# A change to a kernel

A Trainium2 kernel in raw Bass. Each change is traced through the code before it is run; then its result is given, and at the end why.

## The inputs

From the reference program:

~~~python
kernel_name = 'mk_gnn_resnorm_d1_gnn_r8_4d5555'
~~~

The reference program's inputs, by name, type and shape:

~~~text
x: float32 [12500, 128]
src: int32 [200000]
dst: int32 [200000]
edge_type_9: int32 [200000]
L0_gnn_W_msg: float32 [128, 128]
L0_gnn_b_msg: float32 [128]
L0_gnn_edge_embed: float32 [9, 128]
L0_gnn_W_ih: float32 [384, 128]
L0_gnn_W_hh: float32 [384, 128]
L0_gnn_b_ih: float32 [384]
L0_gnn_b_hh: float32 [384]
~~~

## The kernel

This version passes the check below. Parts that the changes do not touch are left out, as marked.

~~~python
import math
import concourse.bass as bass
from concourse import mybir
from contextlib import ExitStack
N, H, E, NT = 12500, 128, 200000, 9
P = 128
G = 4
TILES = 1564
ND = 3072
BN = 256
FB = 128
RUN = 16
NQ = ND // FB
CB0 = ND // BN
MOST = 4
HI = 98
HC = NT + HI
TAIL = N - (HI - 1) * P
SPREAD = math.sqrt(E * math.sqrt(ND / N) * (1 - math.sqrt(ND / N)))
T0 = int((E * math.sqrt(ND / N) - 4.5 * SPREAD) // (G * P)) * G
TC = int((E * math.sqrt(ND / N) + 4.5 * SPREAD) // P) + 2
NG = TILES - T0
GROUPS = NG // G
EP = TILES * P
W = 96
NB = 3
RING = 17
OB = 4
KB = 3 * OB
ROUNDS = TILES // RING
GP = 256
R = 4 * BN
NBLK = (N + BN - 1) // BN
ACC = N + 100
DUMP = N
TW = (G - 1) * NT + P + 1
EPS = 1e-5
MARGIN = 100.0
PARTS = 49
XU = 4
UNITS = -(-HI // XU)
PRE = 22
PER = 2
LEAD = 4
REST = 4
AHEAD = 3
SWITCH = 22
FIRST = 4
STEPS = (3, 4)
SHIFT = 3
TURN_AT = (15, 18)
XS = 3 * HI * H // 2
BW = HC * FB // 2
F32 = mybir.dt.float32
BF16 = mybir.dt.bfloat16
F16 = mybir.dt.float16
I32 = mybir.dt.int32
U16 = mybir.dt.uint16
ALU = mybir.AluOpType
ACT = mybir.ActivationFunctionType
AX = mybir.AxisListType.X
ET = mybir.EngineType
def place(rank):
    return N * (rank / E) ** 2
def width(g):
    r = min(E, T0 * P + 512 * (g + 1))
    nodes = 512 * 2.0 * N * r / (E * E)
    return min(W, 4 * math.ceil((nodes + 7.0 * math.sqrt(512.0) * nodes / 512 + 4) / 4))
def tiles_for(n, m):
    mean = E * (math.sqrt((n + m) / N) - math.sqrt(n / N))
    return math.ceil((mean + 5.5 * math.sqrt(mean) + 1) / P)
def windows_of(run):
    out, n = [], run * RUN
    while n < (run + 1) * RUN:
        m = max([1] + [k for k in range(2, MOST + 1) if n % RUN + k <= RUN and tiles_for(n, k) == 1])
        out.append((n, m, tiles_for(n, m)))
        n += m
    return out
def even_blocks():
    work = {r: sum(t for _, _, t in windows_of(r)) for r in range(ND // RUN)}
    blocks = [[] for _ in range(NQ)]
    for r in sorted(work, key=lambda r: -work[r]):
        room = [b for b in blocks if len(b) < FB // RUN]
        min(room, key=lambda b: sum(work[k] for k in b)).append(r)
    blocks.sort(key=lambda b: sum(work[k] for k in b))
    return [r for b in blocks[:1] + blocks[:0:-1] for r in b]
RUNS = even_blocks()
NODES = [r * RUN + k for r in RUNS for k in range(RUN)]
PLACE = {n: i for i, n in enumerate(NODES)}
DS = [(n, m, k, tiles) for r in RUNS for n, m, tiles in windows_of(r) for k in range(tiles)]
SLOTS_N = len(DS)
J = -(-SLOTS_N // P)
PIECES = [(0, 4), (4, 8), (8, J)]
TURNS = [(a, min(a + 4, J)) for a in range(0, J, 4)]
BANKS = ND // MOST
def pieces(e):
    n, m, _, _ = DS[e]
    out, d = [], 0
    while d < m:
        b, held = divmod(PLACE[n] + d, MOST)
        w = min(m - d, MOST - held)
        out.append((b, held, d, w))
        d += w
    return out
BANK_LAST = {b: e for e in range(SLOTS_N) for b, _, _, _ in pieces(e)}
def slot_table():
    thr = [float(n) for n, _, _, _ in DS] + [0.0] * (J * P - SLOTS_N)
    off = [float(P * k) for _, _, k, _ in DS] + [0.0] * (J * P - SLOTS_N)
    end = [float(n + m) if k == t - 1 else -1.0 for n, m, k, t in DS] + [-1.0] * (J * P - SLOTS_N)
    keys = [n * HC for n in thr]
    return [[t[j * P + p] for t in (thr, off, end, keys) for j in range(J)] for p in range(P)]
STAGES = ("hh", "ms", "ih", "rz", "t2", "th", "yt", "turn", "bn", "sd", "ln")
SLOTS = (("hh", "ms"), ("ih", "rz"), ("t2", "th", "zero"), ("yt",), (), (), (), ("turn",), ("bn",), ("sd", "ln"))
def dense_units():
    units = []
    for q in range(NQ + 1):
        own = [("B", i) for i, d in enumerate(DS) if PLACE[d[0]] // FB == q]
        parts = [("F", q - 1, f) for f in range(PARTS)] if q else []
        dve = sum(0.33 + 0.026 * DS[u[1]][1] for u in own)
        pe = sum(0.03 + 0.045 * DS[u[1]][1] for u in own) + 0.35 * len(parts)
        mixed = sorted([((k + 0.5) / len(own), u) for k, u in enumerate(own)] +
                       [((k + 0.5) / PARTS, u) for k, u in enumerate(parts)])
        span = max(dve / 0.67, pe / 0.70)
        units += [(span / len(mixed), u) for _, u in mixed]
        if q:
            units.append((0.0, ("C", q - 1)))
    return units
def schedule():
    units = dense_units()
    total = sum(w for w, _ in units)
    items, lb, ub, low, clear = [], [], [], ND, ND + R
    first, main = list(range(CB0)), list(range(CB0, NBLK))
    done, spent, active, late, added = 0, 0.0, [], None, 0
    def pick(g, top):
        if first and added >= 2 * (first[0] + 1):
            return first.pop(0)
        if main and (g >= GROUPS or top - MARGIN >= BN * (main[0] + 1)):
            return main.pop(0)
        return None
    def step(g, top):
        nonlocal done, low, clear
        out = []
        for a in list(active):
            slot = a.pop(0)
            for it in slot:
                if it[0] == "zero":
                    clear = max(clear, BN * (it[2] + 1) + R)
            out += slot
            if not a:
                active.remove(a)
        if late is None:
            free = not active
        else:
            free = len(active) < 2 and (not active or len(SLOTS) - len(active[-1]) >= SHIFT - 1)
        b = pick(g, top) if free else None
        if b is not None:
            slots = [[(s, done, b) for s in slot if s != "zero" or b >= CB0] for slot in SLOTS]
            if b >= CB0:
                low = BN * (b + 1)
                if b + 1 < NBLK and (BN * (b + 1) - ND) % R == 0:
                    slots[4].append(("wrap", b + 1))
            done += 1
            active.append(slots)
        return out
    x = PRE
    for g in range(GROUPS):
        ub.append(float(clear - W))
        top = place(min(E, T0 * P + 512 * (g + 1)))
        assert top + MARGIN < clear - W
        chunks = [[("G", g)]]
        for _ in range(PER):
            if x < UNITS + 2:
                chunks.append([("X", x)])
                x += 1
        if not units and late is None and not first:
            late = done
        n = STEPS[late is not None]
        outs = [step(g, place(T0 * P + 512 * g)) for _ in range(n)]
        lb.append(float(low))
        while units and g >= LEAD and spent <= total * (g - LEAD) / (GROUPS - REST - LEAD):
            if units[0][1][0] == "F" and x < UNITS + 2:
                break
            w, u = units.pop(0)
            spent += w
            chunks.append([u])
            if u[0] == "C":
                added += 1
        chunks[min(1, len(chunks) - 1)].append(("GA", g))
        for c in range(n):
            chunks[max(min(1, len(chunks) - 1), (len(chunks) * c) // n)].extend(outs[c])
        for c in chunks:
            items += c
    assert not units and x == UNITS + 2
    items.append(("end",))
    if late is None:
        late = done
    while active or first or main:
        items += step(GROUPS, N)
    return items, lb, ub, late
ITEMS, LB, UB, LATE = schedule()
WG = [width(g) for g in range(GROUPS)]
ORDER = [it[2] for it in ITEMS if it[0] == "hh"]
POS = {b: i for i, b in enumerate(ORDER)}
STORES = [BN // RUN if b < CB0 else 1 for b in ORDER]
def stored(i):
    return 16 * sum(STORES[:i + 1])
def updates_before():
    n, start, out = 0, 0, {}
    for it in ITEMS:
        if it[0] in ("G", "end"):
            start = n
        if it[0] == "hh":
            out[("sums", it[1])] = start
        out[it] = n
        if it[0] == "wrap":
            start = n + 2
        n += {"GA": 1, "zero": 1, "wrap": 2}.get(it[0], 0)
    return out
BEFORE = updates_before()
def wing(i, slow):
    return 0 if slow or i < LATE else (i - LATE + 1) % 2
def before(i, slow):
    j = i - 1
    while j >= 0 and wing(j, slow) != wing(i, slow):
        j -= 1
    return j + 1
def gnn_kernel(nc, x, xT, srcT, dstT, typT, dstG, dstC, dstS, dstB, rec, srcA, typA, dstE, low, table,
               wmT, bmsg, emb, wihT, whhT, bih, bhh, out):
    ctx = ExitStack()
    with ctx:
        def sb(name, shape, dt=F32):
            return ctx.enter_context(nc.sbuf_tensor(name, shape, dt))
        def pb(name, shape):
            return ctx.enter_context(nc.psum_tensor(name, shape, F32))
        def sem(name):
            return ctx.enter_context(nc.semaphore(name))
# ... lines 237 to 247 left out
        def early(n):
            at[0] += n
            assert at[0] <= BW
            return bw[0][:, at[0] - n:at[0]]
        pre = bw[0][:, 0:2 * J * P].bitcast(F16).rearrange("p (c j e) -> p c j e", c=4, j=J)
# ... lines 253 to 316 left out
        x_d = nc.dram_tensor("x_split", (N, 3 * H), BF16, kind="Internal").ap()
        g_d = nc.dram_tensor("g_scratch", (2 * GP,), F32, kind="Internal").ap()
        psb = pb("psb", [P, NB, 512])
# ... lines 320 to 327 left out
        names = ("s_idx s_gl s_dt s_tl s_lb s_w s_io s_id s_d s_mg s_sg s_bg s_fl s_tab s_dc s_so "
                 "s_blk s_ptr s_z s_bad s_sum s_prm s_tm s_te s_cp s_si s_st "
                 "s_used s_oh s_grp s_acc s_ok s_kd s_eb s_fd s_toh s_tr s_sl s_main "
                 "s_pm s_ms s_hh s_pg s_rz s_t2 s_n s_y s_pt s_mv s_sd s_ln s_xc s_p1 s_xe s_p2 s_xl s_xw s_nid s_o").split()
        S = {n: sem(n) for n in names}
        s_g = [sem(f"s_g{i}") for i in range(RING)]
        s_xd = [sem(f"s_xd{i}") for i in range(4)]
        s_fine = [sem(f"s_fine{i}") for i in range(len(PIECES))]
        s_rec = [sem(f"s_rec{i}") for i in range(len(PIECES))]
        s_x = [sem(f"s_x{i}") for i in range(2)]
        def xg32(slot):
            return xg[:, slot, 0:2 * H].bitcast(F32)
        def onehots(g):
            w = WG[g]
            f = ohs[:, g % AHEAD, 0:G * w]
            halves = f.bitcast(BF16).rearrange("p (g w k) -> p g w k", g=G, k=2)
            return f.rearrange("p (g w) -> p g w", g=G), halves[:, :, :, 1]
        def unit(u):
            return u * XU, min((u + 1) * XU, HI)
        def size(b):
            n = min(BN, N - b * BN)
            return b * BN, n, n // 2
        def read_flag(engine):
            return nc.values_load(flag[0:1, 0:1], engines=[engine], min_val=0, max_val=100,
                                  skip_runtime_bounds_check_because="a count of violated conditions")
        def store(sp, i):
            n0, n, q = size(ORDER[i])
            sp.wait_ge(S["s_ln"], i + 1)
            if ORDER[i] < CB0:
                for k in range(BN // RUN):
                    n, p = NODES[n0 + k * RUN], k * RUN // 2
                    sp.dma_start(out[n:n + RUN, :].rearrange("(p s) h -> p (s h)", s=2),
                                 yo[p:p + RUN // 2, :, :].rearrange("p s h -> p (s h)")).then_inc(S["s_o"], 16)
            else:
                sp.dma_start(out[n0:n0 + n, :].rearrange("(p s) h -> p (s h)", s=2),
                             yo[0:q, :, :].rearrange("p s h -> p (s h)")).then_inc(S["s_o"], 16)
        block = ctx.enter_context(nc.Block())
        @block.sync
        def _(sp):
            sp.dma_start(coarseI, dstC.partition_broadcast(P)).then_inc(S["s_dc"], 16)
            def load_x(u):
                if u >= 4:
                    sp.wait_ge(S["s_p1"], u - 3)
                h0, h1 = unit(u)
                full = min(h1, HI - 1)
                sp.dma_start(x1[:, u % 4, 0:(full - h0) * H].rearrange("p (h f) -> p h f", f=H),
                             x[h0 * P:full * P, :].rearrange("(h p) f -> p h f", p=P)).then_inc(s_xd[u % 4], 16)
                if full < h1:
                    sp.dma_start(x1[0:TAIL, u % 4, (full - h0) * H:(h1 - h0) * H],
                                 x[full * P:N, :]).then_inc(s_xd[u % 4], 16)
            load_x(0)
            load_x(1)
            sp.dma_start(gI[:, :, :], dstG).then_inc(S["s_gl"], 16)
            load_x(2)
            load_x(3)
            sp.dma_start(typI, typT).then_inc(S["s_tl"], 16)
            sp.dma_start(sortI, dstS).then_inc(S["s_so"], 16)
            sp.dma_start(dstI, dstT).then_inc(S["s_dt"], 16)
            sp.dma_start(lbF, low).then_inc(S["s_lb"], 16)
            for u in range(4, PRE):
                load_x(u)
            sp.wait_ge(S["s_fl"], 1)
            bad = read_flag(ET.SP)
            def split_out(u):
                h0, h1 = unit(u)
                full = min(h1, HI - 1)
                sp.wait_ge(S["s_xl"], u + 1)
                sp.dma_start(x_d[h0 * P:full * P, :].rearrange("(h p) f -> p h f", p=P),
                             xs[:, h0:full, :, :].rearrange("p h c f -> p h (c f)")).then_inc(S["s_xw"], 16)
                if full < h1:
                    sp.dma_start(x_d[full * P:N, :],
                                 xs[0:TAIL, full, :, :].rearrange("p c f -> p (c f)")).then_inc(S["s_xw"], 16)
            with sp.If(bad == 0):
                for u in range(UNITS + 5):
                    if PRE <= u < UNITS:
                        load_x(u)
                    if u >= 5:
                        split_out(u - 5)
            for i, b in enumerate(ORDER):
                n0, n, q = size(b)
                if i >= 2:
                    sp.wait_ge(S["s_y"], i - 1)
                sp.dma_start(xb[:, i % 2, 0:n], xT[:, n0:n0 + n]).then_inc(s_x[i % 2], 16)
                if i:
                    store(sp, i - 1)
            store(sp, NBLK - 1)
            sp.wait_ge(S["s_o"], stored(NBLK - 1))
        @block.gpsimd
        def _(pool):
            pool.iota(iota[:, :], [[1, MOST * HC]], base=0, channel_multiplier=0,
                      allow_small_or_imprecise_dtypes=True).then_inc(S["s_io"], 1)
            pool.memset(ident[:, :], 0.0).then_inc(S["s_id"], 1)
            pool.wait_ge(S["s_id"], 1)
            pool.affine_select(out=ident[:, :], in_=ident[:, :], compare_op=ALU.not_equal, fill=1.0,
                               base=0, pattern=[[-1, P]], channel_multiplier=1).then_inc(S["s_id"], 1)
            pool.memset(ring[:, :, :], 0.0).then_inc(S["s_z"], 1)
            pool.memset(tohb[:, :, :], 0.0).then_inc(S["s_z"], 1)
            pool.memset(sel[:, :], 0.0).then_inc(S["s_z"], 1)
            pool.wait_ge(S["s_z"], 3)
            pool.memset(sel[:, NT - 1:NT], 1.0).then_inc(S["s_z"], 1)
            pool.wait_ge(S["s_idx"], 16)
            def gather(p, split, idx=idx):
                if p >= RING:
                    pool.wait_ge(S["s_used"], p - RING + 1)
                pool.indirect_dma_start(
                    out=xg[:, p % RING, :] if split else xg32(p % RING), out_offset=None, in_=x_d if split else x,
                    in_offset=bass.IndirectOffsetOnAxis(ap=idx[:, p:p + 1], axis=0),
                ).then_inc(s_g[p % RING], 16)
            for p in range(FIRST):
                gather(p, False)
            for k, (j0, j1) in enumerate(PIECES):
                pool.wait_ge(S["s_blk"], k + 1)
                for j in range(j0, j1):
                    pool.indirect_dma_start(out=fineI[:, j, :], out_offset=None, in_=dstB,
                                            in_offset=bass.IndirectOffsetOnAxis(ap=blkI[:, j:j + 1], axis=0)
                                            ).then_inc(s_fine[k], 16)
            for k, (j0, j1) in enumerate(PIECES):
                pool.wait_ge(S["s_ptr"], k + 1)
                for j in range(j0, j1):
                    pool.indirect_dma_start(out=recI[:, j, :, :].rearrange("p e c -> p (e c)"), out_offset=None,
# ... lines 448 to 453 left out
            with pool.If(bad == 0):
                pool.wait_ge(S["s_xw"], 16 * (UNITS + 1))
                for p in range(SWITCH * G, NG):
                    gather(p, True)
# ... lines 458 to 462 left out
        def _(v):
            cnt = [0]
            def link(ins):
                cnt[0] += 1
                ins.then_inc(S["s_d"], 1)
                v.wait_ge(S["s_d"], cnt[0])
            def more(ins):
                cnt[0] += 1
                ins.then_inc(S["s_d"], 1)
            def settle():
                v.wait_ge(S["s_d"], cnt[0])
# ... lines 474 to 489 left out
            def pointers(k):
                j0, j1 = PIECES[k]
                v.wait_ge(s_fine[k], 16 * (j1 - j0))
                for j in range(j0, j1):
                    more(v.tensor_scalar(junk[:, 0:P], fineI[:, j, :], thr[:, j:j + 1], None, ALU.is_lt, ALU.add,
                                         accum_out=cnt2[:, j:j + 1]))
                    settle()
                c1, c2 = cnt1[:, j0:j1], cnt2[:, j0:j1]
                link(v.scalar_tensor_tensor(out=c2, in0=c1, scalar=float(P), in1=c2, op0=ALU.mult, op1=ALU.add))
                link(v.tensor_tensor(c2, c2, off[:, j0:j1], ALU.add))
                v.tensor_scalar(recP[:, j0:j1], c2, 3.0, None, ALU.mult).then_inc(S["s_ptr"], 1)
# ... lines 501 to 540 left out
            def part(t, k, n):
                return t[:, k * GROUPS:k * GROUPS + n]
# ... lines 543 to 572 left out
            def final(kind, i, b, slow, seen):
# ... lines 574 to 581 left out
                if kind == "t2":
# ... lines 583 to 586 left out
                    v.tensor_tensor(t[:, 1, :], t[:, 0, :], pB[:, BN:BN + n], ALU.add).then_inc(S["s_t2"], 1)
                elif kind == "yt":
                    v.wait_ge(S["s_n"], i + 1)
                    link(v.tensor_tensor(t[:, 0, :], xx, t[:, 1, :], ALU.subtract))
                    link(v.tensor_tensor(t[:, 0, :], t[:, 0, :], r[:, 1, :], ALU.mult))
                    v.wait_ge(S["s_pg"], i + 1)
                    v.scalar_tensor_tensor(out=yT[:, 0:n], in0=xx, scalar=2.0, in1=t[:, 0, :],
                                           op0=ALU.mult, op1=ALU.subtract).then_inc(S["s_y"], 1)
                elif kind == "bn":
                    v.wait_ge(S["s_pt"], i + 1)
                    for s in range(2):
# ... lines 598 to 601 left out
                    ins.then_inc(S["s_mv"], 1)
                elif kind == "ln":
                    v.wait_ge(S["s_sd"], i + 1)
                    if i:
# ... lines 606 to 611 left out
                    v.wait_ge(S["s_ln"], i + 1)
                elif kind == "zero":
                    v.wait_ge(S["s_pm"], i + 1)
                    v.wait_ge(S["s_acc"], seen)
                    v.memset(ring[:, :, o:o + n], 0.0).then_inc(S["s_acc"], 1)
            linked = cnt[0]
            with v.If(bad == 0):
                settle()
                regs = {}
                def prepare(it):
                    if it[0] == "G":
# ... lines 623 to 628 left out
                        v.tensor_tensor(tohb[:, b, 0:G * NT].rearrange("p (g t) -> p g t", t=NT),
                                        typ[:, g * G:g * G + G].unsqueeze(2).to_broadcast([P, G, NT]),
                                        iota[:, 0:NT].unsqueeze(1).to_broadcast([P, G, NT]),
                                        ALU.is_equal).then_inc(S["s_oh"], 1)
                    elif it[0] == "B":
                        a = it[1]
                        group = range(a, min(a + OB, SLOTS_N))
                        if a % (4 * P) == 0:
                            v.wait_ge(S["s_te"], 3 * (a // (4 * P) + 1))
                        if a >= KB:
                            v.wait_ge(S["s_kd"], a - KB + len(group))
                        k, m = len(group), max(DS[e][1] for e in group)
                        def pairs(oh, value, w):
                            w = -(-w // 2)
                            return v.tensor_tensor(
                                oh[:, a % KB:a % KB + k, 0:2 * w].rearrange("p k (c t) -> p k c t", t=2),
                                iota[:, 0:2 * w].rearrange("p (c t) -> p c t", t=2).unsqueeze(1)
                                .to_broadcast([P, k, w, 2]),
                                value[:, a:a + k, :].unsqueeze(2).to_broadcast([P, k, w, 2]), ALU.is_equal)
# ... lines 648 to 654 left out
                                        .unsqueeze(1).to_broadcast([P, k, m, NT]), ALU.is_equal).then_inc(S["s_ok"], 1)
                def load_bases(table, at, k, hi):
                    _, vals = nc.values_load_multi_w_load_instructions(
                        table[0:1, at:at + k], engines=[ET.DVE], min_val=0, max_val=hi,
                        skip_runtime_bounds_check_because="the least destination of a group is a node")
                    return vals
                def consume(it):
                    seen = BEFORE[it]
                    if it[0] == "GA":
                        g = it[1]
                        if g % 4 == 0:
                            for j, q in enumerate(load_bases(gbI, g, min(4, GROUPS - g), R - 1)):
                                regs[g + j] = q
                        v.wait_ge(S["s_grp"], g + 1)
                        if seen:
                            v.wait_ge(S["s_acc"], seen)
                        d = ring[:, :, bass.ds(regs[g], WG[g])]
                        v.tensor_tensor(d, d, g2[:, :, 0:WG[g]], ALU.add).then_inc(S["s_acc"], 1)
                    elif it[0] == "wrap":
                        v.wait_ge(S["s_acc"], seen)
                        m = ring[:, :, 0:W]
                        v.tensor_tensor(m, m, ring[:, :, R:R + W], ALU.add).then_inc(S["s_acc"], 1)
                        v.wait_ge(S["s_acc"], seen + 1)
                        v.memset(ring[:, :, R:R + W], 0.0).then_inc(S["s_acc"], 1)
                    elif it[0] in STAGES or it[0] == "zero":
                        final(*it, False, seen)
                ahead = {None: [("G", 0)]}
                for kind, back in (("G", AHEAD - 1), ("B", KB // OB - 1)):
                    own = [it for it in ITEMS if it[0] == kind and (kind == "G" or it[1] % OB == 0)]
                    for a, it in enumerate(own):
                        if it != ("G", 0):
                            ahead.setdefault((own[a - back] if kind == "B" else ("GA", own[a - back][1])) if a >= back
                                             else ("G", 0), []).append(it)
                for it in ahead[None]:
                    prepare(it)
                for it in ITEMS:
                    consume(it)
                    for nxt in ahead.get(it, []):
                        prepare(nxt)
            with v.Else():
                cnt[0] = linked
                settle()
                v.wait_ge(S["s_p1"], PRE)
                v.wait_ge(S["s_p2"], PRE - 1)
                v.wait_ge(S["s_xe"], PRE - 1)
                v.wait_ge(S["s_xl"], PRE - 2)
                link(v.memset(mem[:, 0:2 * ACC], 0.0))
                v.wait_ge(S["s_st"], 16)
                link(v.tensor_scalar(slow_typ, slow_tI, 0.0, float(NT - 1), ALU.max, ALU.min))
                v.drain().then_inc(S["s_sl"], 1)
                with v.Fori(0, ROUNDS) as i:
                    for s in range(RING):
                        t = i * RING + s
                        v.wait_ge(S["s_tr"], t + 1)
                        v.tensor_tensor(tohs[:, :], slow_typ[:, bass.ds(t, 1)].to_broadcast([P, NT]),
                                        iota[:, 0:NT], ALU.is_equal).then_inc(S["s_toh"], 1)
                        v.wait_ge(S["s_tr"], t + 2)
                        v.memset(spare[:, :], 0.0)
                        with v.Fori(0, P) as e:
                            d = nc.values_load(dstE[0:1, bass.ds(t * P + e, 1)], engines=[ET.DVE],
                                               min_val=0, max_val=DUMP,
                                               skip_runtime_bounds_check_because="a destination is a node")
                            q = whole[:, :, bass.ds(d, 1)]
                            v.tensor_tensor(q, q, g2s[:, :, bass.ds(e, 1)], ALU.add)
                            v.drain()
                        v.drain().then_inc(S["s_sl"], 1)
                v.drain().then_inc(S["s_main"], 1)
                for i, b in enumerate(ORDER):
                    for s in STAGES:
                        final(s, i, b, True, 0)
        @block.tensor
        def _(pe):
            def split(t):
                if t < UNITS:
                    h0, h1 = unit(t)
                    m = (h1 - h0) * H
                    pe.wait_ge(s_xd[t % 4], 16 * (t // 4 + 1) + (16 if h1 == HI else 0))
                    if t >= 4:
                        pe.wait_ge(S["s_xl"], t - 3)
                    pe.matmul(xbank[t % 4][:, 0:m], ident[:, :], x1[:, t % 4, 0:m], start=True, stop=True,
                              skip_group_check=True)
                    pe.wait_ge(S["s_xc"], t + 1)
                    pe.matmul(xbank[t % 4][:, 0:m], nid[:, :], xs[:, h0:h1, 0, :], start=False,
                              stop=True, skip_group_check=True).then_inc(S["s_p1"], 1)
                if 1 <= t <= UNITS:
                    h0, h1 = unit(t - 1)
                    m = (h1 - h0) * H
                    pe.wait_ge(S["s_xe"], t)
                    pe.matmul(xbank[(t - 1) % 4][:, 0:m], nid[:, :], xs[:, h0:h1, 1, :], start=False,
                              stop=True, skip_group_check=True).then_inc(S["s_p2"], 1)
            pe.wait_ge(S["s_id"], 2)
            pe.wait_ge(S["s_nid"], 1)
            def turn(a):
                j0, j1 = TURNS[a]
                pe.wait_ge(S["s_prm"], min(a, len(PIECES) - 1) + 1)
                for c in range(3):
                    i = 3 * a + c
                    if i >= NB:
                        pe.wait_ge(S["s_te"], i - NB + 1)
                    for j in range(j0, j1):
                        ins = pe.matmul(psb[:, i % NB, (j - j0) * P:(j - j0 + 1) * P], pre[:, c, j, :], pid[:, :],
                                        start=True, stop=True, skip_group_check=True)
                    ins.then_inc(S["s_tm"], 1)
            for t in range(PRE):
                split(t)
                if t in TURN_AT:
                    turn(TURN_AT.index(t))
            pe.wait_ge(S["s_bad"], 1)
            pe.matmul(psg[0:1, 2 * P:2 * P + J + 1], one[:, :], badc, start=True, stop=True,
                      skip_group_check=True).then_inc(S["s_sum"], 1)
            for a in range(len(TURN_AT), len(TURNS)):
                turn(a)
            pe.wait_ge(S["s_fl"], 1)
            bad = read_flag(ET.PE)
            def final(kind, i, b, slow, seen):
# ... lines 770 to 775 left out
                if kind == "hh":
                    if slow:
                        pe.wait_ge(S["s_main"], 1)
                    elif b < CB0:
                        pe.wait_ge(S["s_cp"], 2 * b + 2)
                    else:
# ... lines 782 to 786 left out
                    if p:
                        pe.wait_ge(S["s_t2"], p)
                    if i == 0 and not slow:
                        pe.wait_ge(S["s_xl"], UNITS)
                    if w and p == 0:
                        pe.wait_ge(S["s_eb"], BANKS)
                    pe.wait_ge(s_x[i % 2], 16 * (i // 2 + 1))
                    pe.matmul(pB[:, 0:n], whh[:, 2 * H:3 * H], xx, start=True, stop=True, skip_group_check=True)
                    parts = [(0, n, sums)]
                    if slow and b < CB0:
                        parts = [(k, RUN, whole[:, :, NODES[n0 + k]:NODES[n0 + k] + RUN]) for k in range(0, n, RUN)]
                    for k, m, sums in parts:
# ... lines 799 to 804 left out
                        pe.wait_ge(S["s_ln"], p)
                    for k in range(2):
                        pe.matmul(pA[:, k * BN:k * BN + n], whh[:, k * H:(k + 1) * H], xx, start=(k == 0),
                                  stop=False, skip_group_check=True)
                elif kind == "ih":
                    pe.wait_ge(S["s_ms"], i + 1)
                    for k, (bank, o) in enumerate(((pA, 0), (pA, BN), (pB, BN))):
                        ins = pe.matmul(bank[:, o:o + n], wih[:, k * H:(k + 1) * H], yT[:, 0:n], start=(k == 2),
                                        stop=True, skip_group_check=True)
                    ins.then_inc(S["s_pg"], 1)
                elif kind == "turn":
                    pe.wait_ge(S["s_y"], i + 1)
                    yv = yT[:, 0:n].rearrange("f (p s) -> f s p", s=2)
                    for s in range(2):
                        ins = pe.transpose(pA[0:q, s * H:(s + 1) * H], yv[:, s, :], ident[:, :])
                    ins.then_inc(S["s_pt"], 1)
            with pe.If(bad == 0):
                pe.wait_ge(S["s_id"], 2)
                for it in ITEMS:
                    if it[0] == "G":
                        g = it[1]
                        w = WG[g]
                        oh, oh16 = onehots(g)
                        pe.wait_ge(S["s_oh"], g + 1)
                        if g:
                            pe.wait_ge(S["s_acc"], BEFORE[("GA", g - 1)] + 1)
                        for j in range(G):
                            p = g * G + j
                            pe.wait_ge(s_g[p % RING], 16 * (p // RING + 1))
                            if g < SWITCH:
                                ins = pe.matmul(g2[:, 0, 0:w], xg32(p % RING), oh[:, j, :], start=(j == 0),
                                                stop=(j == G - 1), skip_group_check=True)
                            else:
                                for c in range(3):
                                    ins = pe.matmul(g2[:, 0, 0:w], xg[:, p % RING, c * H:(c + 1) * H], oh16[:, j, :],
                                                    start=(j == 0 and c == 0), stop=(j == G - 1 and c == 2),
                                                    skip_group_check=True)
                            ins.then_inc(S["s_used"], 1)
                        for j in range(G):
                            ins = pe.matmul(g2[:, 1, 0:w], tohb[:, g % AHEAD, j * NT:j * NT + P], oh16[:, j, :], start=False,
                                            stop=(j == G - 1), skip_group_check=True)
                        ins.then_inc(S["s_grp"], 1)
                    elif it[0] == "X":
                        split(it[1])
                    elif it[0] == "B":
                        e = it[1]
                        _, _, k, tiles = DS[e]
                        if e % OB == 0:
                            pe.wait_ge(S["s_ok"], e // OB + 1)
                        for bank, held, d, m in pieces(e):
                            if bank >= NB and held == 0 and k == 0:
                                pe.wait_ge(S["s_eb"], bank - NB + 1)
                            ins = pe.matmul(psb[:, bank % NB, held * HC:(held + m) * HC], ohl[:, e % KB, :],
                                            ohk[:, e % KB, d * HC:(d + m) * HC], start=(k == 0), stop=(k == tiles - 1),
                                            skip_group_check=True)
                        ins.then_inc(S["s_kd"], 1)
                    elif it[0] == "F":
                        _, q, f = it
                        if f == 0:
                            pe.wait_ge(S["s_eb"], (q + 1) * FB // MOST)
                            if q == 0:
                                pe.wait_ge(S["s_xl"], UNITS)
                            elif q >= 2:
                                pe.wait_ge(S["s_cp"], q - 1)
                        for h in range(HI * f // PARTS, HI * (f + 1) // PARTS):
                            kk = P if h < HI - 1 else TAIL
                            for c in range(3):
                                ins = pe.matmul(psf[:, q % 2, 0:FB], xs[0:kk, h, c, :], Bb[q % 2][0:kk, NT + h, :],
                                                start=(h == 0 and c == 0), stop=(h == HI - 1 and c == 2),
                                                skip_group_check=True)
                        if f == PARTS - 1:
                            for t in range(NT):
                                ins = pe.matmul(psf[:, q % 2, FB:2 * FB], sel[:, NT - 1 - t:NT - 1 - t + P], Bb[q % 2][:, t, :], start=False,
                                                stop=(t == NT - 1), skip_group_check=True)
                            ins.then_inc(S["s_fd"], 1)
                    elif it[0] in STAGES:
                        final(*it, False, BEFORE[("sums", it[1])] if it[0] == "hh" else 0)
            with pe.Else():
                pe.wait_ge(S["s_id"], 2)
                pe.drain().then_inc(S["s_tr"], 1)
                with pe.Fori(0, ROUNDS) as i:
                    for s in range(RING):
                        t = i * RING + s
                        pe.wait_ge(s_g[s], (i + 1) * 16)
                        pe.wait_ge(S["s_toh"], t + 1)
                        pe.wait_ge(S["s_sl"], t + 1)
                        pe.transpose(g2s[:, 0, :], xg32(s), ident[:, :]).then_inc(S["s_used"], 1)
                        pe.transpose(g2s[0:NT, 1, :], tohs[:, :], ident[:, :]).then_inc(S["s_tr"], 1)
                for i, b in enumerate(ORDER):
                    for s in STAGES:
                        final(s, i, b, True, 0)
        @block.scalar
        def _(act):
# ... lines 898 to 905 left out
            act.dma_start(bh[:, :], bhh).then_inc(S["s_w"], 16)
            def split(t):
                if t < UNITS:
                    h0, h1 = unit(t)
                    act.wait_ge(s_xd[t % 4], 16 * (t // 4 + 1) + (16 if h1 == HI else 0))
                    act.copy(xs[:, h0:h1, 0, :], x1[:, t % 4, 0:(h1 - h0) * H].rearrange("p (h f) -> p h f", f=H)
                             ).then_inc(S["s_xc"], 1)
                for back, c, done, ready in ((1, 1, "s_xe", "s_p1"), (2, 2, "s_xl", "s_p2")):
                    if back <= t < UNITS + back:
                        h0, h1 = unit(t - back)
                        act.wait_ge(S[ready], t - back + 1)
                        act.copy(xs[:, h0:h1, c, :], xbank[(t - back) % 4][:, 0:(h1 - h0) * H]
                                 .rearrange("p (h f) -> p h f", f=H)).then_inc(S[done], 1)
            def turned(a):
                j0, j1 = TURNS[a]
                cols, n = slice(j0 * P, j1 * P), (j1 - j0) * P
                for c in range(3):
                    i = 3 * a + c
                    act.wait_ge(S["s_tm"], i + 1)
                    if c < 2:
                        act.copy(prm[:, c, cols, :], psb[:, i % NB, 0:n].unsqueeze(2).to_broadcast([P, n, 2])
                                 ).then_inc(S["s_te"], 1)
                    else:
                        act.copy(dtyp[:, cols], psb[:, i % NB, 0:n]).then_inc(S["s_te"], 1)
            for t in range(PRE):
                split(t)
                if t == 8:
                    act.wait_ge(S["s_mg"], 1)
                    act.dma_start(g_d.rearrange("(a p j) -> p a j", a=2, j=2), mm[:, :, :]).then_inc(S["s_sg"], 16)
                if t == 10:
                    act.wait_ge(S["s_sg"], 16)
                    act.dma_start(gm.rearrange("p a g -> p (a g)"), g_d.partition_broadcast(P)).then_inc(S["s_bg"], 16)
                if t in TURN_AT:
                    turned(TURN_AT.index(t))
            for a in range(len(TURN_AT), len(TURNS)):
                turned(a)
            act.wait_ge(S["s_fl"], 1)
            bad = read_flag(ET.Activation)
            def final(kind, i, b, slow):
                n0, n, q = size(b)
                w = wing(i, slow)
                p = before(i, slow)
                pA, pB = banks[w]
                rz, tn, msg = rzs[w], tns[w], yTs[w]
                if kind == "ms":
                    act.wait_ge(S["s_pm"], i + 1)
                    if p:
                        act.wait_ge(S["s_pt"], p)
                    if w and p == 0:
                        act.wait_ge(S["s_fd"], NQ)
                    act.copy(msg[:, 0:n], pB[:, BN:BN + n]).then_inc(S["s_ms"], 1)
                elif kind == "rz":
                    act.wait_ge(S["s_pg"], i + 1)
                    if p:
                        act.wait_ge(S["s_y"], p)
                    for k in range(2):
                        act.activation(rz[:, k, 0:n], pA[:, k * BN:k * BN + n], ACT.Sigmoid,
                                       bias=bs[:, k:k + 1], scale=1.0 if k == 0 else -1.0).then_inc(S["s_rz"], 1)
                elif kind == "th":
                    act.wait_ge(S["s_t2"], i + 1)
                    act.activation(tn[:, 1, 0:n], tn[:, 1, 0:n], ACT.Tanh, bias=bi[:, 2:3]).then_inc(S["s_n"], 1)
                elif kind == "sd":
                    act.wait_ge(S["s_mv"], i + 1)
                    if i:
                        act.wait_ge(S["s_ln"], i)
                    act.activation(sd[0:q, :], mv[0:q, :, 1], ACT.Sqrt, bias=eps[0:q, 0:1]).then_inc(S["s_sd"], 1)
            with act.If(bad == 0):
                for it in ITEMS:
                    if it[0] == "X":
                        split(it[1])
                    elif it[0] == "B":
                        e = it[1]
                        for bank, _, _, _ in pieces(e):
                            if BANK_LAST[bank] != e:
                                continue
                            q, n = bank * MOST // FB, bank * MOST % FB
                            act.wait_ge(S["s_kd"], e + 1)
                            if q >= 2 and n == 0:
                                act.wait_ge(S["s_fd"], q - 1)
                            act.copy(Bb[q % 2][:, :, n:n + MOST],
                                     psb[:, bank % NB, 0:MOST * HC].rearrange("p (d h) -> p h d", h=HC)
                                     ).then_inc(S["s_eb"], 1)
                    elif it[0] == "C":
                        q = it[1]
                        o = q % 2 * FB
                        act.wait_ge(S["s_fd"], q + 1)
                        if q >= 2:
                            act.wait_ge(S["s_pm"], POS[q // 2 - 1] + 1)
                        act.copy(den[0:NT, 1, o:o + FB], psf[0:NT, q % 2, FB:2 * FB])
                        act.copy(den[:, 0, o:o + FB], psf[:, q % 2, 0:FB]).then_inc(S["s_cp"], 1)
                    elif it[0] in STAGES:
                        final(*it, False)
            with act.Else():
                act.dma_start(slow_idx, srcA).then_inc(S["s_si"], 16)
                act.dma_start(slow_tI, typA).then_inc(S["s_st"], 16)
                for i, b in enumerate(ORDER):
                    for s in STAGES:
                        final(s, i, b, True)
def kernel(x, src, dst, edge_type_9, L0_gnn_W_msg, L0_gnn_b_msg, L0_gnn_edge_embed, L0_gnn_W_ih,
           L0_gnn_W_hh, L0_gnn_b_ih, L0_gnn_b_hh):
    import numpy as np
    import concourse.bacc as bacc
    from concourse.bass_utils import run_bass_kernel_spmd
    cut = T0 * P
    def lay(a):
        return np.ascontiguousarray(a)
    def turned(a, fill):
        a = np.asarray(a)
        return np.concatenate([a[cut:], np.full(EP - E, fill, a.dtype), a[:cut]])
    def by_tile(a, fill):
        return lay(turned(a, fill).reshape(TILES, P).T)
    def repeated(a, n):
        return np.concatenate([a, np.repeat(a[-1:], n - a.shape[0])])
# ... lines 1019 to 1022 left out
    def rows(a, fill, part):
        return lay(turned(a, fill)[part].reshape(-1, P).T)
# ... lines 1025 to 1049 left out
    args = [nc.dram_tensor(f"in_{k}", a.shape, mybir.dt.from_np(a.dtype), kind="ExternalInput").ap()
            for k, a in arrays.items()]
    out = nc.dram_tensor("out_0", (N, H), F32, kind="ExternalOutput").ap()
# ... lines 1053 to 1056 left out
~~~

## The check

Each version is built for the chip and then run in the instruction-level simulator with its race detector on. The run must end, and the outputs must be finite and agree with the reference within bounds. A version can fail by a data race, a semaphore race, a deadlock, NaN or inf, wrong values, a read of memory that it has not written, or a refusal by the build. The simulator fills memory that was never written with NaN and refuses most reads of bytes that still belong to an earlier tile.

## Change 1, to the kernel above

~~~diff
--- before.py
+++ after.py
@@ -39,7 +39,7 @@
 PARTS = 49
 XU = 4
 UNITS = -(-HI // XU)
-PRE = 22
+PRE = UNITS + 2
 PER = 2
 LEAD = 4
 REST = 4
@@ -384,7 +384,7 @@
             sp.dma_start(sortI, dstS).then_inc(S["s_so"], 16)
             sp.dma_start(dstI, dstT).then_inc(S["s_dt"], 16)
             sp.dma_start(lbF, low).then_inc(S["s_lb"], 16)
-            for u in range(4, PRE):
+            for u in range(4, UNITS):
                 load_x(u)
             sp.wait_ge(S["s_fl"], 1)
             bad = read_flag(ET.SP)
@@ -398,11 +398,8 @@
                     sp.dma_start(x_d[full * P:N, :],
                                  xs[0:TAIL, full, :, :].rearrange("p c f -> p (c f)")).then_inc(S["s_xw"], 16)
             with sp.If(bad == 0):
-                for u in range(UNITS + 5):
-                    if PRE <= u < UNITS:
-                        load_x(u)
-                    if u >= 5:
-                        split_out(u - 5)
+                for u in range(UNITS):
+                    split_out(u)
             for i, b in enumerate(ORDER):
                 n0, n, q = size(b)
                 if i >= 2:
@@ -694,10 +691,8 @@
             with v.Else():
                 cnt[0] = linked
                 settle()
-                v.wait_ge(S["s_p1"], PRE)
-                v.wait_ge(S["s_p2"], PRE - 1)
-                v.wait_ge(S["s_xe"], PRE - 1)
-                v.wait_ge(S["s_xl"], PRE - 2)
+                for done in ("s_p1", "s_p2", "s_xe", "s_xl"):
+                    v.wait_ge(S[done], UNITS)
                 link(v.memset(mem[:, 0:2 * ACC], 0.0))
                 v.wait_ge(S["s_st"], 16)
                 link(v.tensor_scalar(slow_typ, slow_tI, 0.0, float(NT - 1), ALU.max, ALU.min))
~~~

### Trace

**Step 1, the diff in order.**
- Hunk 1: `PRE = 22` becomes `PRE = UNITS + 2`. It touches the `range(PRE)` loops on PE and Act, `x = PRE` in `schedule()`, and the X items.
- Hunk 2: SP loads `range(4, UNITS)` before the flag. It touches `x1` and `s_xd`.
- Hunk 3: in the SP branch, 25 calls of `split_out` replace the mixed loop. It touches `xs`, `x_d`, `s_xw`.
- Hunk 4: the DVE slow branch waits for `UNITS` on `s_p1`, `s_p2`, `s_xe`, `s_xl`, before it clears `mem`.

**Step 2, constants.** `UNITS = -(-98 // 4)` = 25, defined one line above `PRE`, so `PRE` = 27. In `schedule()`, `x` starts at 27, `x < UNITS + 2` is false, and no X item is made. The closing `assert not units and x == UNITS + 2` has 27 == 27 for its second half.

**Step 3, do the other items move?** Before, x ran 22..26 with `PER = 2`, so it reached 27 at g = 2. Units are popped only from `g >= LEAD` = 4, so the F break on `x < UNITS + 2` never acted in the old version either. T0 is 764: E·sqrt(ND/N) is about 99148, less about 1006, over 512 gives 191, times 4. The first top is about 2989, and a main block needs 3328 + 100. `first` needs `added >= 2`. So `outs` is empty in the first three groups, where the chunk count changed. GA then lands in chunk 0 behind G. `LB`, `UB`, `ORDER`, `LATE` and the `BEFORE` counts keep their values, and `assert top + MARGIN < clear - W` sees the same numbers.

**Step 4, GA in G's chunk.** Does a wait now point backwards? ITEMS begins G0, GA0, G1, GA1. PE on G1 waits `s_acc` for `BEFORE[("GA", 0)] + 1` = 1, which DVE gives at GA0 after `s_grp` 1 from PE's G0. DVE prepares G1 and G2 after G0 and G3 after GA1. No cycle appears.

**Step 5, SP loads by hand.** `load_x(4)` waits `s_p1` 1, `load_x(21)` waits 18, `load_x(24)` waits 21. `s_p1` 21 comes from PE `split(20)`, which follows `turn(1)` at t = 18. That turn waits `s_prm` 2, which the DVE preamble supplies; its printed pieces depend on gathers on the Pool queue and on SP loads issued before this loop (`dstG`, `typT`, `dstS`, `dstT`, `low`). Nothing SP issues after `load_x(24)` feeds them in the printed lines. The raise of `s_prm` is left out.

**Step 6, PE against Act.** At t, PE waits `s_xl` t-3; Act produces `s_xl` t-2 during its iteration t-1 minus one step, so the exact count needs checking: with `back` = 2 at Act's t', unit t'-2 gives `s_xl` t'-1. For PE t = 24 the wait is 21, given at Act t' = 22. Act at 22 needs `s_p2` 21, from PE t = 21, and `s_p1` 22, from PE t = 21. Both precede PE 24. At t = 25 PE issues only the second-residual matmul for unit 24, `s_p2` 25. At t = 26 PE issues nothing, while Act copies unit 24 and gives `s_xl` 25. All four counters end at 25. `TURN_AT` (15, 18) sits at the same place on both engines; the third turn still follows both loops.

**Step 7, reuse of `x1` and `s_xd`.** Unit 24 goes to slot 0. Its load waits for `s_p1` 21, so unit 20 has been read by PE; Act's read came first, because PE's counted matmul waits `s_xc` 21. `s_xd[0]` gets 7 loads plus the tail: 128. Unit 24 waits 16·7 + 16 = 128, a full total. Unit 20's wait for 96 was met before those increments could start. Full counts are what the Trainium skill's "DMA: Bandwidth & Descriptors" requires.

**Step 8, tail.** h = 97 loads 84 rows; rows 84..127 of that slot keep unit 20's finite data. `F` reads `xs[0:kk...]` with kk = TAIL there, and the store uses `xs[0:TAIL, full...]`. No unwritten bytes are read.

**Step 9, `split_out`.** Each call waits `S["s_xl"], u + 1`, so removing the five-unit lag removes no ordering. Units 0..23 give one increment of 16 each, unit 24 two: 26·16 = 416. Pool waits `16 * (UNITS + 1)` = 416, the whole total. No SP load remains in the branch, and Act and PE no longer depend on that branch for X.

**Step 10, PSUM.** Could the last `xbank` matmuls meet another bank user? They now precede the `psg` sum and the main items in PE order. The final Act reads are ordered by `wait_ge(S["s_xl"], UNITS)` before F of q = 0 and before the first `hh`. The bank map is left out. Turns use `psb` as before, and later turns wait on `s_te`.

**Step 11, slow branch.** The preamble now makes 25 of each counter, so all four waits can be met. `s_xl` 25 and `s_p1` 25 cover Act's writes and PE's reads of every unit before `link(v.memset(mem[:, 0:2 * ACC], 0.0))`.

**Step 12, early writes to `xs` h = 88..97.** Does preamble scratch live there? The printed scratch, `early` and `pre`, is cut from `bw[0]` and bounded by `assert at[0] <= BW`. Those new writes touch `xs` only. The placement of some preamble tensors is left out, so this rests on the printed allocations.

**Step 13, forecast.** The riskiest new access is Act's writing of units 22..24 into `xs` while DVE still does its preamble; printed scratch lies in `bw[0]`, bounded by that assert. The next is the reload of `x1` slot 0, closed by `sp.wait_ge(S["s_p1"], u - 3)`. Every counter reaches its awaited value and the main items are otherwise unchanged. The version should pass, with the hidden placement as the remaining doubt.

Verdict before the run: it passes the check (chance of passing: 86 in 100).

### Result

The version failed with a data race.

~~~text
PsumBankConflict: PSUM bank conflict (core 0): PE WRITE(psb) and the earlier Activation READ(psb) both use PSUM bank 0, partitions 0-31, and nothing orders them: the earlier instruction is Activation instruction #96 and engine PE is only synchronized with Activation instructions through #95.
Prior Instruction I-35168 : ACT TensorCopy wait:S[s_tm]>=10 out=[dt.float16@prm_set+3072:[[6656, 128], [1, 256]]] in=[dt.float32@psb_set:[[1536, 128], [1, 128], [0, 2]]]  update:S[s_te]++1
Current Instruction I-18545 :  PE Matmult wait:S[s_ok]>=1 out=[dt.float32@psb_set:[[1536, 128], [1, 107]]] in=[dt.bfloat16@ohk_set:[[5136, 128], [1, 107]], dt.bfloat16@ohl_set:[[1536, 128], [1, 128]]] start_tensor_calc=True stop_tensor_calc=True tile_size=(128, 128) tile_position=(0, 0)  update:S[s_kd]++1
~~~

## Why change 1 failed

Another version passed the same check. Against the failing version:

~~~diff
--- before.py
+++ after.py
@@ -40,7 +40,6 @@
 XU = 4
 UNITS = -(-HI // XU)
 PRE = UNITS + 2
-PER = 2
 LEAD = 4
 REST = 4
 AHEAD = 3
@@ -162,24 +161,17 @@
             done += 1
             active.append(slots)
         return out
-    x = PRE
     for g in range(GROUPS):
         ub.append(float(clear - W))
         top = place(min(E, T0 * P + 512 * (g + 1)))
         assert top + MARGIN < clear - W
         chunks = [[("G", g)]]
-        for _ in range(PER):
-            if x < UNITS + 2:
-                chunks.append([("X", x)])
-                x += 1
         if not units and late is None and not first:
             late = done
         n = STEPS[late is not None]
         outs = [step(g, place(T0 * P + 512 * g)) for _ in range(n)]
         lb.append(float(low))
         while units and g >= LEAD and spent <= total * (g - LEAD) / (GROUPS - REST - LEAD):
-            if units[0][1][0] == "F" and x < UNITS + 2:
-                break
             w, u = units.pop(0)
             spent += w
             chunks.append([u])
@@ -190,7 +182,7 @@
             chunks[max(min(1, len(chunks) - 1), (len(chunks) * c) // n)].extend(outs[c])
         for c in chunks:
             items += c
-    assert not units and x == UNITS + 2
+    assert not units
     items.append(("end",))
     if late is None:
         late = done
@@ -839,11 +831,11 @@
                             ins = pe.matmul(g2[:, 1, 0:w], tohb[:, g % AHEAD, j * NT:j * NT + P], oh16[:, j, :], start=False,
                                             stop=(j == G - 1), skip_group_check=True)
                         ins.then_inc(S["s_grp"], 1)
-                    elif it[0] == "X":
-                        split(it[1])
                     elif it[0] == "B":
                         e = it[1]
                         _, _, k, tiles = DS[e]
+                        if e == 0:
+                            pe.wait_ge(S["s_te"], 3 * len(TURNS))
                         if e % OB == 0:
                             pe.wait_ge(S["s_ok"], e // OB + 1)
                         for bank, held, d, m in pieces(e):
@@ -966,9 +958,7 @@
                     act.activation(sd[0:q, :], mv[0:q, :, 1], ACT.Sqrt, bias=eps[0:q, 0:1]).then_inc(S["s_sd"], 1)
             with act.If(bad == 0):
                 for it in ITEMS:
-                    if it[0] == "X":
-                        split(it[1])
-                    elif it[0] == "B":
+                    if it[0] == "B":
                         e = it[1]
                         for bank, _, _, _ in pieces(e):
                             if BANK_LAST[bank] != e:
~~~

The cause is a dropped transitive order. With J = 13 there are four `TURNS`; the 128-column read in the message fits the one-tile last turn. Act reads transposed banks i = 0..11 and raises `s_te` to 12. PE waits only `pe.wait_ge(S["s_te"], i - NB + 1)`, so the last such wait, at i = 11, is for 9. The read at i = 9 (`s_tm` >= 10, bank 9 % 3 = 0) gives the tenth increment, and PE never waits for it. That matches Act #96 against "through #95".

The first B matmul writes bank 0. `if bank >= NB` skips its bank wait, and `s_ok` reaches back only to `s_te` 3, through DVE's prepare. Before change 1, PE's X item for unit 22 came first and waited `s_xc` 23. Act raised that only after all its `turned` copies. `PRE = UNITS + 2` removed every X item.

Hunk 4 adds `pe.wait_ge(S["s_te"], 3 * len(TURNS))` at `e == 0`, which is 12 and covers i = 9, 10 and 11. It is a cure. The rule comes from the message and the Trainium skill's "PSUM — Partial Sum Buffer": two engines on one bank and quadrant need ordering. An actual overlap on a chip raises `PSUM_COLLISION` and spoils reads. Whether it would occur with four or more groups in between is not run.

The trace in hindsight. Step 10 went wrong: "Turns use `psb` as before, and later turns wait on `s_te`." It assumed that these waits cover every Act read. They stop at 9 of 12, and the next writer of `psb`, the B branch, was never checked. Steps 2 and 3 established that no X item remains but counted only the effect on item order, not the waits that left with `split(it[1])`: for unit 22, `s_xc` >= 23. Reading the B branch's waits (`s_ok`, and `s_eb` only for `bank >= NB`) beside Act's order, all `turned` calls and then ITEMS, shows the gap before any run.

Step 4 also misstates one place: with `AHEAD - 1` = 2, DVE prepares G1 after G0 but G2 only after GA0. Its conclusion that no cycle appears stands, since PE's G2 already waits for the update of GA1. The final doubt about hidden placement pointed away from the fault.

To carry over. When work interleaved after a prologue is moved into that prologue, list the cross-engine waits that leave the main stream, and check that the first main write to each reused PSUM bank still waits for the prologue's last read of it.
